# A change to a kernel

A Trainium2 kernel in raw Bass. Each change is traced through the code before it is run; then its result is given, and at the end why.

## The inputs

From the reference program:

~~~python
kernel_name = 'mk_flamingo_gated_d2_seqx_r4_70f2af'
~~~

The reference program's inputs, by name, type and shape:

~~~text
x: float32 [4, 512, 256]
ctx_1024: float32 [4, 64, 256]
mask_1x1xSxS2_ik0: int32 [1, 1, 512, 64]
g_xattn: float32 [2]
g_ffn: float32 [2]
L0_xattn_Wq: float32 [256, 256]
L0_xattn_Wk: float32 [256, 256]
L0_xattn_Wv: float32 [256, 256]
L0_xattn_Wo: float32 [256, 256]
L0_ffn_Wr: float32 [256, 8]
L0_ffn_br: float32 [8]
L0_ffn_W1: float32 [8, 256, 1024]
L0_ffn_b1: float32 [8, 1024]
L0_ffn_W2: float32 [8, 1024, 512]
L0_ffn_b2: float32 [8, 512]
L0_ffn_W3: float32 [8, 512, 256]
L0_ffn_b3: float32 [8, 256]
L1_xattn_Wq_w: float32 [256, 256]
L1_xattn_Wq_b: float32 [256]
L1_xattn_Wk_w: float32 [256, 256]
L1_xattn_Wk_b: float32 [256]
L1_xattn_Wv_w: float32 [256, 256]
L1_xattn_Wv_b: float32 [256]
L1_xattn_Wo_w: float32 [256, 256]
L1_xattn_Wo_b: float32 [256]
L1_ffn_gate_w: float32 [2, 256]
L1_ffn_w1: float32 [2, 256, 1024]
L1_ffn_b1: float32 [2, 1024]
L1_ffn_w2: float32 [2, 1024, 256]
L1_ffn_b2: float32 [2, 256]
L1_ffn_sw1: float32 [256, 1024]
L1_ffn_sb1: float32 [1024]
L1_ffn_sw2: float32 [1024, 256]
L1_ffn_sb2: float32 [256]
~~~

## The kernel

This version passes the check below. Parts that the changes do not touch are left out, as marked.

~~~python
import numpy as np
from contextlib import ExitStack
import concourse.bass as bass
from concourse import mybir
F32 = mybir.dt.float32
F32R = mybir.dt.float32r
BF16 = mybir.dt.bfloat16
I32 = mybir.dt.int32
ALU = mybir.AluOpType
ACT = mybir.ActivationFunctionType
AX = mybir.AxisListType
B, S, D = 4, 512, 256
KEYS = 64
HEADS = 16
HD = D // HEADS
P = 128
T = B * S
NT = T // P
TB = S // P
C = D // P
PAIRS = HEADS // 2
HPC = HEADS // C
E0, F1, F2 = 8, 1024, 512
E1, FH = 2, 1024
M1, M2, MH = F1 // P, F2 // P, FH // P
SLOT = 256
# ... lines 27 to 29 left out
EPS = 1e-5
# ... lines 31 to 37 left out
def f32(ap):
    return ap.bitcast(F32)
def mm3(nc, out, wh, wl, xh, xl, start, stop):
    nc.tensor.matmul(out, wh, xh, start=start, stop=False)
    nc.tensor.matmul(out, wh, xl, start=False, stop=False)
    return nc.tensor.matmul(out, wl, xh, start=False, stop=stop)
def normalise(nc, pool, mv, half, tmp, rstd, shift, step, count):
    def link(ins):
        nonlocal count
        count += 1
        ins.then_inc(step, 1)
        pool.wait_ge(step, count)
    link(nc.gpsimd.tensor_scalar(half, mv[:, :, 1], EPS, -0.5, ALU.add, ALU.mult))
    for _ in range(3):
        link(nc.gpsimd.tensor_tensor(tmp, rstd, rstd, ALU.mult))
        link(nc.gpsimd.tensor_tensor(tmp, tmp, half, ALU.mult))
        link(nc.gpsimd.tensor_scalar(tmp, tmp, 1.5, None, ALU.add))
# ... lines 55 to 72 stand in the diff
    link(nc.vector.tensor_tensor(eq, lg, top[:, :, None].to_broadcast([P, TB, E0]), ALU.is_ge))
    link(nc.vector.tensor_tensor(eq, eq, rank[:, None, :].to_broadcast([P, TB, E0]), ALU.mult))
    link(nc.vector.tensor_reduce(top, eq, AX.X, ALU.max))
    nc.vector.tensor_tensor(oh, eq, top[:, :, None].to_broadcast([P, TB, E0]), ALU.is_ge).then_inc(done, 1)
def rank_rows(nc, out, below, ones, oh, seen, base):
    nc.tensor.matmul(out, below, oh, start=True, stop=False)
    for i in range(1, TB):
        nc.tensor.matmul(out[:, i:TB], ones, oh[:, i - 1:i].to_broadcast([P, TB - i, E0]), start=False, stop=False)
    nc.tensor.matmul(out, ones, seen[:, None, :].to_broadcast([P, TB, E0]), start=False, stop=False)
    return nc.tensor.matmul(out, ones, base[:, None, :].to_broadcast([P, TB, E0]), start=False, stop=True)
# ... lines 83 to 86 left out
def sigmoid_attention(nc, k, io):
# ... lines 88 to 94 left out
    with ctx:
        def sb(name, shape, dt=F32):
            return ctx.enter_context(nc.sbuf_tensor(f"a_{name}", shape, dt))
        def sem(name):
            k["spent"].append(nc.alloc_semaphore(name=f"a_{name}"))
            return k["spent"][-1]
        w_raw, ctx_raw = k["w_raw"], k["ctx_raw"]
        w_hi, w_lo = sb("w_hi", [P, 4, C, D], F32R), sb("w_lo", [P, 4, C, D], F32R)
        kT = sb("kT", [P, C, B, KEYS])
        kz_hi, kz_lo = (sb(n, [P, C, B, PAIRS // C, 2, KEYS], F32R) for n in ("kz_hi", "kz_lo"))
        odd = sb("odd", [P, 2])
        vz = sb("vz", [P, B, PAIRS, 2 * HD])
        ln_st = sb("ln_st", [P, TB, 6])
# ... lines 108 to 114 stand in the diff
        rw = sb("rw", [P, C, E0])
        xrT = sb("xrT", [P, C, S])
        ctx_hi, ctx_lo = (sb(n, [P, C, B, 2, KEYS], F32R) for n in ("ctx_hi", "ctx_lo"))
        br = sb("br", [P, E0])
        prob = sb("prob", [P, PAIRS, S])
# ... lines 120 to 126 left out
        wh_ok, wl_ok, kp_done, kT_ok, odd_ok, kzh_ok, kzl_ok = (
            sem(n) for n in ("wh_ok", "wl_ok", "kp_done", "kT_ok", "odd_ok", "kzh_ok", "kzl_ok"))
        vp_done, vz_ok, vz0, kz0 = sem("vp_done"), sem("vz_ok"), sem("vz0"), sem("kz0")
        wk_ld, n0_ok, rp_ok = sem("wk_ld"), sem("n0_ok"), sem("rp_ok")
        bn_ok, mv_ok, rs_ok, ln_step = sem("bn_ok"), sem("mv_ok"), sem("rs_ok"), sem("ln_step")
        n1_ok, t1_done, th1_ok, tl1_ok = (sem(n) for n in ("n1_ok", "t1_done", "th1_ok", "tl1_ok"))
        n2_ok, t2_done, th2_ok = sem("n2_ok"), sem("t2_done"), sem("th2_ok")
        q_done, qh_ok, ql_ok = sem("q_done"), sem("qh_ok"), sem("ql_ok")
        s_done, p_ok, pv_done, oh_ok, ol_ok = (sem(n) for n in ("s_done", "p_ok", "pv_done", "oh_ok", "ol_ok"))
        y_done, y_used, lg_done, lg_ok = (sem(n) for n in ("y_done", "y_used", "lg_done", "lg_ok"))
# ... lines 137 to 142 left out
        ps = k["ps"]
        block = ctx.enter_context(nc.Block(no_gpsimd_drain=True))
        @block.sync
        def _(sp):
# ... lines 147 to 171 left out
        def _(pool):
            nc.gpsimd.memset(k["ident"][:], 0.0).then_inc(i_ok, 1)
            nc.gpsimd.memset(k["head_rows"][:], 1.0).then_inc(i_ok, 1)
# ... lines 175 to 178 left out
            nc.gpsimd.affine_select(out=k["head_rows"][:], in_=k["head_rows"][:], compare_op=ALU.is_ge, fill=0.0,
                                    base=0, pattern=[[-HD, HPC]], channel_multiplier=1).then_inc(i_ok, 1)
            pool.wait_ge(i_ok, 5)
            nc.gpsimd.affine_select(out=k["head_rows"][:], in_=k["head_rows"][:], compare_op=ALU.is_ge, fill=0.0,
                                    base=HD - 1, pattern=[[HD, HPC]], channel_multiplier=-1).then_inc(mk_ok, 1)
# ... lines 184 to 200 left out
            pool.wait_ge(rs_ok, 1)
            normalised(0, 0, xq, n0_ok, range(HALF, TB))
            nc.gpsimd.memset(vz[:], 0.0).then_inc(vz0, 1)
# ... lines 204 to 233 left out
        def _(act):
            def input_hi(b):
                act.wait_ge(t1_done, b + 1)
                nc.scalar.activation(k["xT_hi"][:, :, b * S:(b + 1) * S], ps[:, 0:2, :], ACT.Copy).then_inc(th1_ok, 1)
            def q_hi(b):
                act.wait_ge(q_done, b + 1)
                if b >= 2:
                    act.wait_ge(s_done, PAIRS * (b - 1))
                nc.scalar.activation(qT_hi[:, b % 2], ps[:, 2:4, :], ACT.Copy).then_inc(qh_ok, 1)
            def sigmoid(b, pairs):
                for j in pairs:
                    n = b * PAIRS + j
                    act.wait_ge(s_done, n + 1)
                    if b:
                        act.wait_ge(pv_done, C * (b - 1) + j // QUADS + 1)
                    nc.scalar.activation(prob[:, j], ps[:, 4 + n % 2, :], ACT.Sigmoid, scale=SCALE).then_inc(p_ok, 1)
            def output_hi(b, c):
                if b and c == 0:
                    act.wait_ge(y_done, TB * b)
                act.wait_ge(pv_done, C * b + c + 1)
                nc.scalar.activation(oT_hi[:, c], ps[:, 6 + c, :], ACT.Copy).then_inc(oh_ok, 1)
            act.wait_ge(i_ok, 5)
            flat = kz_hi[:].rearrange("p c b r a n -> p (c b r a n)").rearrange("p (a n) -> p a n", n=P)
            nc.scalar.activation(flat, k["ident"][:, None, :].to_broadcast([P, KZ // P, P]), ACT.Copy, scale=0.0).then_inc(kz0, 1)
            act.wait_ge(k["ctx_ld"], 16)
            nc.scalar.activation(ctx_hi[:], ctx_raw[:, :, :, None, :].to_broadcast([P, C, B, 2, KEYS]), ACT.Copy).then_inc(ctxh_ok, 1)
            act.wait_ge(wk_ld, 16)
            def weights_hi(w):
                nc.scalar.activation(w_hi[:, w], w_raw[:, w], ACT.Copy).then_inc(wh_ok, 1)
# ... lines 263 to 268 left out
            act.wait_ge(rs_ok, 1)
# ... lines 270 to 279 left out
            nc.scalar.activation(kT[:].rearrange("p c b n -> p c (b n)"), ps[:, 4:6, 0:B * KEYS], ACT.Copy).then_inc(kT_ok, 1)
# ... lines 281 to 283 left out
            def spread(j):
                for a in range(2):
                    r = slice(2 * HD * j, 2 * HD * (j + 1))
                    nc.scalar.activation(kz_hi[r, :, :, j, a, :].rearrange("p c b n -> p (c b) n"),
                                         kT[r].rearrange("p c b n -> p (c b) n"), ACT.Copy, scale=odd[r, a:a + 1]).then_inc(kzh_ok, 1)
# ... lines 289 to 293 left out
            for s in range(B + 1):
# ... lines 295 to 305 left out
                if s == B:
                    act.wait_ge(rs_ok, B + 1)
                    normalised(LAST, B - 1, k["xn"][:, (B - 1) * TB:, :], n2_ok)
                if s >= 1:
                    act.wait_ge(t2_done, s)
                    if s > 1:
                        act.wait_ge(lg_done, s - 1)
                    nc.scalar.activation(xrT[:], ps[:, 0:2, :], ACT.Copy).then_inc(th2_ok, 1)
# ... lines 314 to 318 left out
        def _(dve):
            def statistics(b, kind):
# ... lines 321 to 326 left out
                for i in range(TB):
                    last = nc.vector.bn_aggr(ln_mv[:, q, i, :], ln_st[:, i, :])
                last.then_inc(bn_ok, 1)
                dve.wait_ge(bn_ok, 3 * q + 2)
                nc.vector.tensor_scalar(ln_var[:], ln_mv[:, q, :, 1], EPS, None, ALU.add).then_inc(bn_ok, 1)
                dve.wait_ge(bn_ok, 3 * q + 3)
                nc.vector.tensor_scalar(ln_rstd[:, q].bitcast(I32), ln_var[:].bitcast(I32), -0.5, float(RSQRT_SEED),
# ... lines 334 to 340 stand in the diff
                statistics(b, 0)
            def input_lo(b):
                dve.wait_ge(th1_ok, b + 1)
                nc.vector.tensor_tensor(k["xT_lo"][:, :, b * S:(b + 1) * S], ps[:, 0:2, :],
                                        f32(k["xT_hi"][:, :, b * S:(b + 1) * S]), ALU.subtract).then_inc(tl1_ok, 1)
            def q_lo(b):
                dve.wait_ge(qh_ok, b + 1)
                nc.vector.tensor_tensor(qT_lo[:, b % 2], ps[:, 2:4, :], f32(qT_hi[:, b % 2]), ALU.subtract).then_inc(ql_ok, 1)
# ... lines 349 to 351 left out
            def residual(b):
                if b == 0:
                    dve.wait_ge(tg_ok, 1)
                for i in range(TB):
                    n = b * TB + i
                    dve.wait_ge(y_done, n + 1)
                    nc.vector.scalar_tensor_tensor(out=k["x"][:, n, :], in0=ps[:, 2 + n % 2, 0:D], scalar=k["tg"][:, 0:1],
                                                   in1=k["x"][:, n, :], op0=ALU.mult, op1=ALU.add).then_inc(y_used, 1)
                    dve.wait_ge(y_used, n + 1)
                    last = nc.vector.bn_stats(ln_st[:, i, :], k["x"][:, n, :])
                last.then_inc(bn_ok, 1)
            def logits(b):
                dve.wait_ge(lg_done, b + 1)
                lg = ps[:, 2, 0:TB * E0].rearrange("p (i e) -> p i e", e=E0)
                nc.vector.tensor_tensor(k["lg0"][:, b * TB:(b + 1) * TB, :], lg,
                                        br[:, None, :].to_broadcast([P, TB, E0]), ALU.add).then_inc(lg_ok, 1)
            links = [0]
            def link(ins):
                links[0] += 1
                ins.then_inc(r_link, 1)
                dve.wait_ge(r_link, links[0])
            def choose(b):
                if b == 0:
                    dve.wait_ge(r_ld, 2 * E0 + 2)
                dve.wait_ge(lg_ok, b + 1)
# ... lines 377 to 387 left out
            nc.vector.tensor_reduce(odd[:], k["head_rows"][:].rearrange("p (j a) -> p a j", a=2), AX.X, ALU.add).then_inc(odd_ok, 1)
# ... lines 389 to 397 left out
            def spread_lo(j):
                for a in range(2):
# ... lines 400 to 402 left out
                    nc.vector.scalar_tensor_tensor(out=lo, in0=kT[r].rearrange("p c b n -> p (c b) n"), scalar=odd[r, a:a + 1], in1=f32(hi),
                                                   op0=ALU.mult, op1=ALU.subtract).then_inc(kzl_ok, 1)
# ... lines 405 to 415 left out
            for b in range(B):
                dve.wait_ge(vp_done, C * (b % C + 1))
                src = ps[:, 6 + b % C, b // C * D:(b // C + 1) * D].rearrange("p (j a d) -> p j a d", a=2, d=HD)
# ... lines 419 to 421 left out
                last.then_inc(vz_ok, 1)
# ... lines 423 to 446 left out
        def _(pe):
            def input_T(b):
                if b:
                    pe.wait_ge(n1_ok, b)
                    pe.wait_ge(tl1_ok, b)
                else:
                    pe.wait_ge(n0_ok, 2)
                if b >= 3:
                    pe.wait_ge(th2_ok, b - 2)
                for c in range(C):
                    for i in range(TB):
                        last = nc.tensor.transpose(ps[:, c, i * P:(i + 1) * P], xq[:, i, c * P:(c + 1) * P], k["ident"][:])
                last.then_inc(t1_done, 1)
# ... lines 460 to 483 left out
            def rows_T(b):
# ... lines 485 to 492 left out
                last.then_inc(t2_done, 1)
            def logits(b):
                pe.wait_ge(th2_ok, b + 1)
                pe.wait_ge(c_ld, 32)
                pe.wait_ge(ql_ok, min(b + 3, B))
                pe.wait_ge(y_used, TB * (b + 1))
# ... lines 499 to 503 left out
            def scores(b, pairs):
                for j in pairs:
                    n = b * PAIRS + j
                    c, r = divmod(j, QUADS)
                    if n >= 2:
                        pe.wait_ge(p_ok, n - 1)
                    if n < QUADS:
                        pe.wait_ge(kzl_ok, 2 * r + 2)
                    hi, lo = (t[:, c, b, r].rearrange("p a n -> p (a n)") for t in (kz_hi, kz_lo))
                    mm3(nc, ps[:, 4 + n % 2, :], hi, lo, qT_hi[:, b % 2, c], qT_lo[:, b % 2, c], True, True).then_inc(s_done, 1)
            def weighted(b, c):
                pe.wait_ge(p_ok, b * PAIRS + (c + 1) * QUADS)
                if b == 0:
                    pe.wait_ge(vz_ok, B)
                if b:
                    pe.wait_ge(ol_ok, C * (b - 1) + c + 1)
                for j in range(QUADS):
                    last = nc.tensor.matmul(ps[2 * HD * j:2 * HD * (j + 1), 6 + c, :], vz[:, b, c * QUADS + j, :],
                                            prob[:, c * QUADS + j, :], start=True, stop=True)
                last.then_inc(pv_done, 1)
# ... lines 524 to 542 left out
            for b in (0, 2, 1, 3):
# ... lines 544 to 546 left out
                last.then_inc(vp_done, 1)
            pe.wait_ge(kT_ok, 1)
            pe.wait_ge(ql_ok, 1)
            for s in range(B + 1):
# ... lines 551 to 561 left out
                if 2 <= s < B:
                    pe.wait_ge(tl1_ok, min(s + 2, B))
# ... lines 564 to 573 left out
                if s < B:
                    pe.wait_ge(ql_ok, min(s + 2, B))
                    if s >= 1:
                        pe.wait_ge(lg_ok, s)
                    project(s)
                if s + 2 < B:
                    input_T(s + 2)
def softmax_attention(nc, k, io):
    NORMS = [(0, 0), (1, 0), (2, 0), (3, 0), (0, 1), (1, 1), (2, 1), (3, 1)]
    NTH = {n: i for i, n in enumerate(NORMS)}
    TICKS = NT + 2 * TB + 3
# ... lines 585 to 591 stand in the diff
            return ctx.enter_context(nc.sbuf_tensor(f"s_{name}", shape, dt))
        def sem(name):
            return ctx.enter_context(nc.semaphore(f"s_{name}"))
        kz_hi, kz_lo, vz, w_raw = k["kz_hi"], k["kz_lo"], k["vz"], k["w_raw"]
# ... lines 596 to 602 stand in the diff
        oT_hi, oT_lo = sb("oT_hi", [P, C, S], F32R), sb("oT_lo", [P, C, S], F32R)
        bq, bo = sb("bq", [P, C]), sb("bo", [P, D])
        bo_hi, bo_lo, ones_r = sb("bo_hi", [P, D], F32R), sb("bo_lo", [P, D], F32R), sb("ones_r", [P, P], F32R)
        rw, rw_hi, rw_lo = sb("rw", [P, C, E1]), sb("rw_hi", [P, C, E1], F32R), sb("rw_lo", [P, C, E1], F32R)
        mask_i, cap = sb("mask_i", [P, TB, KEYS], I32), sb("cap", [P, TB, KEYS])
        sc = sb("sc", [P, 3, HEADS, KEYS])
        top = sb("top", [P, 2, HEADS])
        pT = sb("pT", [P, PAIRS, S])
# ... lines 611 to 617 left out
        bn_ok, mv_ok, rs_ok, ln_step = sem("bn_ok"), sem("mv_ok"), sem("rs_ok"), sem("ln_step")
        n1_ok, t1_done, th1_ok, tl1_ok = (sem(n) for n in ("n1_ok", "t1_done", "th1_ok", "tl1_ok"))
        n2_ok, t2_done, th2_ok, tl2_ok = (sem(n) for n in ("n2_ok", "t2_done", "th2_ok", "tl2_ok"))
        q_done, qh_ok, ql_ok = sem("q_done"), sem("qh_ok"), sem("ql_ok")
        s_done, cl_ok, mx_ok, sub_ok, p_ok, den_ok, sum_ok, nm_ok = (
            sem(n) for n in ("s_done", "cl_ok", "mx_ok", "sub_ok", "p_ok", "den_ok", "sum_ok", "nm_ok"))
        pt_done, pc_ok, pv_done, oh_ok, ol_ok = (sem(n) for n in ("pt_done", "pc_ok", "pv_done", "oh_ok", "ol_ok"))
        y_done, y_used, lg_done, lg_ok = (sem(n) for n in ("y_done", "y_used", "lg_done", "lg_ok"))
        fb_ld, f1_ld, f2_ld = sem("fb_ld"), [sem(f"f1_ld{h}") for h in range(2)], [sem(f"f2_ld{h}") for h in range(2)]
        f1h_ok, f1l_ok, f2h_ok, f2l_ok = (sem(n) for n in ("f1h_ok", "f1l_ok", "f2h_ok", "f2l_ok"))
        u_hb, u_relu, u_hh, u_hl, u_y, u_used = (sem(n) for n in ("u_hb", "u_relu", "u_hh", "u_hl", "u_y", "u_used"))
        WQ, WO = range(2)
        ps = k["ps"]
        kb_ld, ctxh_ok, ctxl_ok, kwh_ok, kwl_ok, kp_done, kT_ok, kzh_ok, kzl_ok, vp_done, vz_ok = (
            sem(n) for n in ("kb_ld", "ctxh_ok", "ctxl_ok", "kwh_ok", "kwl_ok", "kp_done", "kT_ok", "kzh_ok", "kzl_ok",
                             "vp_done", "vz_ok"))
        kTh_ok, kTl_ok = sem("kTh_ok"), sem("kTl_ok")
# ... lines 635 to 641 stand in the diff
        def value_rows(b):
            return ps[:, 4 + b % 2, b // 2 * D:(b // 2 + 1) * D]
        def by_head(t):
            return t.rearrange("p (m n) -> p m n", n=KEYS)
        CLD = 16 * 3
        sw1_hi, sw1_lo, sw2_hi, sw2_lo = k["sw1_hi"], k["sw1_lo"], k["sw2_hi"], k["sw2_lo"]
        block = ctx.enter_context(nc.Block(no_gpsimd_drain=True))
        @block.sync
        def _(sp):
            sp.dma_start(bk[:], io["bk"]).then_inc(kb_ld, 16)
            sp.dma_start(bv[:], io["bv"]).then_inc(kb_ld, 16)
# ... lines 653 to 659 left out
            for h in range(2):
                sp.dma_start(f32(sw1_lo(h)), k["fw"][0, E1, :, h * FH:(h + 1) * FH]).then_inc(f1_ld[h], 16)
            sp.wait_ge(s_done, NT // 2)
            for h in range(2):
                sp.dma_start(f32(sw2_lo(h)), k["fw"][1, E1, :, h * FH:(h + 1) * FH]).then_inc(f2_ld[h], 16)
        @block.gpsimd
        def _(pool):
            def gather(b):
# ... lines 668 to 683 stand in the diff
                    nc.gpsimd.tensor_tensor(sc[:, n % 3], sc[:, n % 3], top[:, n % 2, :, None].to_broadcast([P, HEADS, KEYS]),
                                            ALU.subtract).then_inc(sub_ok, 1)
                if 1 <= n < NT + 1:
                    pool.wait_ge(sum_ok, n)
                    nc.gpsimd.tensor_tensor(sc[:, (n - 1) % 3], sc[:, (n - 1) % 3],
                                            rden[:, (n - 1) % 2, :, None].to_broadcast([P, HEADS, KEYS]), ALU.mult).then_inc(nm_ok, 1)
# ... lines 690 to 692 left out
                if n in W1_AT:
                    h = W1_AT.index(n)
                    pool.wait_ge(f1h_ok, h + 1)
                    nc.gpsimd.tensor_tensor(sw1_lo(h), f32(sw1_lo(h)), f32(sw1_hi(h)), ALU.subtract).then_inc(f1l_ok, 1)
# ... lines 697 to 700 left out
        def _(act):
            def norm(b, kind, out, done):
                q = NTH[b, kind]
                act.wait_ge(rs_ok, q + 1)
# ... lines 705 to 708 left out
            def norm_1(b):
                if b:
                    act.wait_ge(t1_done, b)
                norm(b, 0, xq, n1_ok)
            def transposed_hi(b, done, ok):
                act.wait_ge(done, b + 1)
                nc.scalar.activation(k["xT_hi"][:, :, b * S:(b + 1) * S], ps[:, 0:2, :], ACT.Copy).then_inc(ok, 1)
# ... lines 716 to 722 left out
            def hidden(u):
                for m in range(MH):
# ... lines 725 to 728 left out
                    nc.scalar.activation(u32[:, m % TB, :], ps[:, 6 + m % 2, 0:SLOT], ACT.Relu,
                                         bias=k["fb1"][:, E1 * MH + m:E1 * MH + m + 1]).then_inc(u_relu, 1)
            nc.scalar.activation(ctx_hi, k["ctx_raw"][:, :, :, None, :].to_broadcast([P, C, B, 2, KEYS]), ACT.Copy).then_inc(ctxh_ok, 1)
            act.wait_ge(k["wa_ld"], 32)
            for w in range(2):
                nc.scalar.activation(kw_hi[:, w], w_raw[:, w], ACT.Copy).then_inc(kwh_ok, 1)
            for w in range(2):
                nc.scalar.activation(w_hi[:, w], w_raw[:, 2 + w], ACT.Copy).then_inc(wh_ok, 1)
            act.wait_ge(kp_done, 1)
            act.wait_ge(kb_ld, 32)
            for m in range(C):
                last = nc.scalar.activation(kT.rearrange("p (b c n) -> p b c n", b=B, c=C)[:, :, m, :],
                                            ps[:, 2 + m, 0:B * KEYS].rearrange("p (b n) -> p b n", b=B), ACT.Identity, bias=bk[:, m:m + 1])
            last.then_inc(kT_ok, 1)
            act.wait_ge(kT_ok, 1)
            nc.scalar.activation(kT_hi.bitcast(F32R), kT, ACT.Copy).then_inc(kTh_ok, 1)
            act.wait_ge(kTh_ok, 1)
            for h in range(HPC):
# ... lines 747 to 755 stand in the diff
                if r == 1 and b + 1 < B:
                    q_hi(b + 1)
                if r == 3 and 0 <= b - 1 < B:
                    act.wait_ge(pv_done, b)
                    if b >= 2:
                        act.wait_ge(y_done, b - 1)
                    nc.scalar.activation(oT_hi[:], ps[:, 2:4, :], ACT.Copy).then_inc(oh_ok, 1)
# ... lines 763 to 768 stand in the diff
                        act.wait_ge(pv_done, (n - 2) // TB)
# ... lines 770 to 783 stand in the diff
                    transposed_hi(b + 2, t1_done, th1_ok)
                if n == NT:
                    act.wait_ge(s_done, NT)
                    for h in range(2):
                        act.wait_ge(f2_ld[h], 16)
                        nc.scalar.activation(sw2_hi(h), f32(sw2_lo(h)), ACT.Copy).then_inc(f2h_ok, 1)
# ... lines 790 to 792 left out
        def _(dve):
            def statistics(b, kind):
# ... lines 795 to 799 left out
                for i in range(TB):
                    last = nc.vector.bn_aggr(ln_mv[:, q, i, :], ln_st[:, i, :])
                last.then_inc(bn_ok, 1)
                dve.wait_ge(bn_ok, 3 * q + 2)
                nc.vector.tensor_scalar(ln_var[:], ln_mv[:, q, :, 1], EPS, None, ALU.add).then_inc(bn_ok, 1)
                dve.wait_ge(bn_ok, 3 * q + 3)
# ... lines 806 to 812 stand in the diff
                xb = k["x"][:, b * TB:(b + 1) * TB, :]
                nc.vector.scalar_tensor_tensor(out=xb, in0=k["xn"][:, b * TB:(b + 1) * TB, :], scalar=k["tg"][:, 2:3],
                                               in1=xb, op0=ALU.mult, op1=ALU.add).then_inc(xa_ok, 1)
                if b == 0:
                    dve.wait_ge(kTh_ok, 1)
                    nc.vector.tensor_tensor(kT_lo, kT, kT_hi, ALU.subtract).then_inc(kTl_ok, 1)
                dve.wait_ge(xa_ok, b + 1)
                statistics(b, 0)
            def transposed_lo(b, th, tl):
                dve.wait_ge(th, b + 1)
                nc.vector.tensor_tensor(k["xT_lo"][:, :, b * S:(b + 1) * S], ps[:, 0:2, :],
                                        f32(k["xT_hi"][:, :, b * S:(b + 1) * S]), ALU.subtract).then_inc(tl, 1)
            def q_lo(b):
# ... lines 826 to 829 left out
                last.then_inc(ql_ok, 1)
            def bounded(n):
# ... lines 832 to 840 left out
                nc.vector.tensor_reduce(top[:, n % 2], sc[:, n % 3], AX.X, ALU.max).then_inc(mx_ok, 1)
            def reciprocals(n):
# ... lines 843 to 845 left out
                nc.vector.tensor_reduce(den[:, n % 2], sc[:, n % 3], AX.X, ALU.add).then_inc(den_ok, 1)
                dve.wait_ge(den_ok, n + 1)
                nc.vector.reciprocal(rden[:, n % 2], den[:, n % 2]).then_inc(sum_ok, 1)
            def residual(b):
                dve.wait_ge(y_done, b + 1)
                xb = k["x"][:, b * TB:(b + 1) * TB, :]
                nc.vector.scalar_tensor_tensor(out=xb, in0=ps[:, 0:2, :].rearrange("p a (t d) -> p (a t) d", d=D), scalar=k["tg"][:, 1:2],
                                               in1=xb, op0=ALU.mult, op1=ALU.add).then_inc(y_used, 1)
                dve.wait_ge(y_used, b + 1)
# ... lines 855 to 861 stand in the diff
                for m in range(MH):
                    q = u * MH + m
                    dve.wait_ge(u_relu, q + 1)
# ... lines 865 to 874 left out
            nc.vector.tensor_tensor(ctx_lo.rearrange("p c b t n -> p (c b) t n"),
                                    k["ctx_raw"][:].rearrange("p c b n -> p (c b) n")[:, :, None, :].to_broadcast([P, C * B, 2, KEYS]),
                                    f32(ctx_hi.rearrange("p c b t n -> p (c b) t n")), ALU.subtract).then_inc(ctxl_ok, 1)
            for w in range(2):
                dve.wait_ge(kwh_ok, w + 1)
                nc.vector.tensor_tensor(kw_lo[:, w], w_raw[:, w], f32(kw_hi[:, w]), ALU.subtract).then_inc(kwl_ok, 1)
# ... lines 881 to 896 stand in the diff
            nc.vector.memset(cap[:, 0, :], 1.0).then_inc(cst_ok, 1)
            dve.wait_ge(cst_ok, 3)
            nc.vector.tensor_tensor(rw_lo[:], rw[:], f32(rw_hi[:]), ALU.subtract).then_inc(cst_ok, 1)
            nc.vector.tensor_tensor(bo_lo[:], bo[:], f32(bo_hi[:]), ALU.subtract).then_inc(cst_ok, 1)
            nc.vector.tensor_copy(ones_r[:].rearrange("p (a n) -> p a n", a=2), cap[:, 0:1, :].to_broadcast([P, 2, KEYS])).then_inc(cst_ok, 1)
            dve.wait_ge(cst_ok, 6)
# ... lines 903 to 912 stand in the diff
                if n < NT:
# ... lines 914 to 926 stand in the diff
                    if 0 <= b - 2 < B:
                        residual(b - 2)
# ... lines 929 to 931 left out
                if r == 3:
                    if b + 2 < B:
                        transposed_lo(b + 2, th1_ok, tl1_ok)
# ... lines 935 to 940 stand in the diff
                    add_shared(SECOND[n - 1])
        @block.tensor
        def _(pe):
            def input_T(b):
                pe.wait_ge(n1_ok, b + 1)
                if b:
                    pe.wait_ge(tl1_ok, b)
                for c in range(C):
                    for i in range(TB):
                        last = nc.tensor.transpose(ps[:, c, i * P:(i + 1) * P], xq[:, i, c * P:(c + 1) * P], k["ident"][:])
                last.then_inc(t1_done, 1)
            def q_proj(b):
                pe.wait_ge(tl1_ok, b + 1)
                pe.wait_ge(wl_ok, WQ + 1)
                if b:
                    pe.wait_ge(ql_ok, b)
                if b >= 3:
                    pe.wait_ge(ol_ok, b - 2)
                for m in range(C):
                    for c in range(C):
                        w = slice(m * P, (m + 1) * P)
                        last = mm3(nc, ps[:, 2 + m, :], w_hi[:, WQ, c, w], w_lo[:, WQ, c, w],
                                   k["xT_hi"][:, c, b * S:(b + 1) * S], k["xT_lo"][:, c, b * S:(b + 1) * S], c == 0, c == C - 1)
                last.then_inc(q_done, 1)
# ... lines 965 to 970 stand in the diff
                t = slice(i * P, (i + 1) * P)
                for c in range(C):
                    last = mm3(nc, ps[:, 6 + c, :], qT_hi[:, b % 2, c, t], qT_lo[:, b % 2, c, t],
                               kz_hi[:, b, c, :], kz_lo[:, b, c, :], True, True)
                last.then_inc(s_done, 1)
            def probs_T(n):
                if n == 0:
                    pe.wait_ge(vz_ok, B)
                pe.wait_ge(nm_ok, n + 1)
                if n:
                    pe.wait_ge(pc_ok, n)
                for j in range(PAIRS):
# ... lines 983 to 995 stand in the diff
                for i in range(TB):
                    o, t = ps[:, i // 2, (i % 2) * D:(i % 2 + 1) * D], slice(i * P, (i + 1) * P)
                    for c in range(C):
                        mm3(nc, o, oT_hi[:, c, t], oT_lo[:, c, t], w_hi[:, WO, c, :], w_lo[:, WO, c, :], c == 0, False)
# ... lines 1000 to 1002 left out
            def rows_T(b):
# ... lines 1004 to 1007 left out
                last.then_inc(t2_done, 1)
            def logits(b):
                pe.wait_ge(tl2_ok, b + 1)
# ... lines 1011 to 1017 stand in the diff
                pe.wait_ge(tl2_ok, u * SLOT // S + 1)
                pe.wait_ge(f1l_ok, 2)
                t = slice(u * SLOT, (u + 1) * SLOT)
                for m in range(MH):
# ... lines 1022 to 1026 left out
                    w = slice(m * P, (m + 1) * P)
# ... lines 1028 to 1031 left out
            def second_layer(u):
                pe.wait_ge(f2l_ok, 2)
                for t in range(HALVES):
                    if u:
                        pe.wait_ge(u_used, HALVES * (u - 1) + t + 1)
                    else:
                        pe.wait_ge(pc_ok, NT)
# ... lines 1039 to 1048 left out
            for m in range(C):
                for c in range(C):
                    w = slice(m * P, (m + 1) * P)
                    last = mm3(nc, ps[:, 2 + m, 0:B * KEYS], kw_hi[:, 0, c, w], kw_lo[:, 0, c, w],
# ... lines 1053 to 1055 left out
            for b in range(B):
                for c in range(C):
                    last = mm3(nc, value_rows(b), ctx_hi[:, c, b].rearrange("p t n -> p (t n)"),
                               ctx_lo[:, c, b].rearrange("p t n -> p (t n)"), kw_hi[:, 1, c, :], kw_lo[:, 1, c, :], c == 0, c == C - 1)
                last.then_inc(vp_done, 1)
# ... lines 1061 to 1078 stand in the diff
                        q_proj(b + 1)
                    if 0 <= b - 2 < B:
                        pe.wait_ge(tl1_ok, min(b + 2, B))
                        if b >= 3:
# ... lines 1083 to 1089 stand in the diff
                        pe.wait_ge(y_used, b - 1)
                    if b >= 3:
                        pe.wait_ge(lg_ok, b - 2)
                    input_T(b + 2)
                if r == 3 and 0 <= b - 2 < B:
                    pe.wait_ge(tl1_ok, min(b + 3, B))
                    pe.wait_ge(y_used, b - 1)
                    if b >= 3:
                        pe.wait_ge(lg_ok, b - 2)
# ... lines 1099 to 1107 left out
def routing_steps(nc, k, L, sb, sem):
# ... lines 1109 to 1122 left out
    step = sb("step", [P, T // SLOT])
# ... lines 1124 to 1132 left out
        sem(n) for n in ("r_chain", "consts", "oh_ok", "pre_ok", "pos_ok", "scat", "meta_ok"))
    if L:
        exp_step = sem("exp_step")
    ps = k["ps"]
    def on_pool(pool, meanwhile):
        for e in range(E):
            nc.gpsimd.memset(rank[:, e:e + 1], float(E - e)).then_inc(consts, 1)
        for j in range(T // SLOT):
            nc.gpsimd.memset(step[:, j:j + 1], float(j * SLOT)).then_inc(consts, 1)
# ... lines 1142 to 1158 left out
    def on_dve(dve, between=lambda step: None):
        chain = [0]
        def link(ins):
            chain[0] += 1
            ins.then_inc(chain_s, 1)
            dve.wait_ge(chain_s, chain[0])
# ... lines 1165 to 1171 left out
        if L:
            link(nc.vector.tensor_reduce(top[:], lg[:], AX.X, ALU.max))
            nc.vector.tensor_tensor(eq[:], lg[:], top[:, :, None].to_broadcast([P, NT, E]), ALU.subtract).then_inc(exp_step, 1)
# ... lines 1175 to 1189 left out
        link(nc.vector.scalar_tensor_tensor(out=word[:], in0=ends[:, 1:E + 1], scalar=float(1 << BITS), in1=ends[:, 0:E],
                                            op0=ALU.mult, op1=ALU.add))
        link(nc.vector.scalar_tensor_tensor(out=word[:], in0=seen[:, 0:E], scalar=float(1 << 2 * BITS), in1=word[:],
                                            op0=ALU.mult, op1=ALU.add))
# ... lines 1194 to 1217 left out
def experts_phase(nc, k, io):
    BL = M1 + M2
    ctx = ExitStack()
    with ctx:
        def sb(name, shape, dt=F32):
            return ctx.enter_context(nc.sbuf_tensor(f"e_{name}", shape, dt))
        def sem(name):
            return ctx.enter_context(nc.semaphore(f"e_{name}"))
# ... lines 1226 to 1248 left out
        gelu_ok, hh_ok, hl_ok, y_done, y_used = (sem(n) for n in ("gelu_ok", "hh_ok", "hl_ok", "y_done", "y_used"))
        ps, meta, xs, ys = k["ps"], k["meta0"], k["xs0"], k["ys0"]
        vz = k["vz"]
        LAST, UNITS = B - 1, T // SLOT
# ... lines 1253 to 1255 left out
        step, over = sb("r_step", [P, UNITS]), sb("r_over", [P, E0, UNITS])
        slots, some, ends, seen, ones, word = (sb(n, [P, w]) for n, w in (
            ("r_slots", E0), ("r_some", E0), ("r_ends", E0 + 1), ("r_prior", E0 + 1), ("r_ones", E0), ("r_word", E0)))
        spare, count = sb("r_spare", [P, E0]), sb("r_count", [P, SLOTS0 + 1])
# ... lines 1260 to 1262 left out
        after, gone = sb("r_after", [P, NT, E0]), sb("r_gone", [P, NT])
# ... lines 1264 to 1268 left out
        def _(sp):
# ... lines 1270 to 1289 left out
        def _(pool):
# ... lines 1291 to 1339 left out
        def _(act):
# ... lines 1341 to 1386 left out
        def _(dve):
# ... lines 1388 to 1418 left out
            def link(ins):
                nonlocal links
                links += 1
                ins.then_inc(r_link, 1)
                dve.wait_ge(r_link, links)
# ... lines 1424 to 1484 left out
        def _(pe):
# ... lines 1486 to 1535 left out
def last_ffn_phase(nc, k, io, out):
    FF = E1 + 1
    UNITS = T // SLOT
    PB = UNITS // B
    ctx = ExitStack()
    with ctx:
        def sb(name, shape, dt=F32):
            return ctx.enter_context(nc.sbuf_tensor(f"f_{name}", shape, dt))
        def sem(name):
            return ctx.enter_context(nc.semaphore(f"f_{name}"))
# ... lines 1546 to 1579 left out
        relu_ok, hh_ok, hl_ok, y_done, y_used = (sem(n) for n in ("relu_ok", "hh_ok", "hl_ok", "y_done", "y_used"))
        ps, meta, xs, ys = k["ps"], k["meta1"], k["xs1"], k["ys1"]
# ... lines 1582 to 1588 left out
        def _(sp):
# ... lines 1590 to 1600 left out
        def _(pool):
# ... lines 1602 to 1610 left out
            for e in range(E1):
                n0, n1, _ = slots_of(nc, pool, meta, e, SLOTS1)
# ... lines 1613 to 1627 left out
        def _(act):
# ... lines 1629 to 1648 left out
            for e in range(E1):
                n0, n1, _ = slots_of(nc, act, meta, e, SLOTS1)
# ... lines 1651 to 1658 left out
        def _(dve):
            chain = [0]
            def link(ins):
                chain[0] += 1
                ins.then_inc(chain_s, 1)
                dve.wait_ge(chain_s, chain[0])
# ... lines 1665 to 1712 left out
            for e in range(E1):
                n0, n1, _ = slots_of(nc, dve, meta, e, SLOTS1)
# ... lines 1715 to 1736 left out
        def _(pe):
# ... lines 1738 to 1777 left out
            for e in range(E1):
                n0, n1, _ = slots_of(nc, pe, meta, e, SLOTS1)
# ... lines 1780 to 1786 left out
def build(nc, io, out):
    ctx = ExitStack()
    with ctx:
        def sb(name, shape, dt=F32):
            return ctx.enter_context(nc.sbuf_tensor(name, shape, dt))
        k = {
            "ps": ctx.enter_context(nc.psum_tensor("psum", [P, 8, 512], F32)),
# ... lines 1794 to 1796 left out
            "head_rows": sb("head_rows", [P, HPC]),
# ... lines 1798 to 1819 left out
            k["xT_hi"], k["xT_lo"] = isb("xT_hi_0", [P, C, T], F32R), isb("xT_lo_0", [P, C, T], F32R)
            sigmoid_attention(nc, k, io)
        k["kz_hi"], k["kz_lo"] = (sb(n, [P, B, C, HPC * KEYS], F32R) for n in ("kz_hi", "kz_lo"))
        k["vz"] = sb("vz", [P, B, PAIRS, 2 * HD])
        experts_phase(nc, k, io)
        k["xT_hi"], k["xT_lo"] = sb("xT_hi_1", [P, C, T], F32R), sb("xT_lo_1", [P, C, T], F32R)
        k["fb1"] = sb("fb1", [P, (E1 + 1) * MH])
        sw1_hi, sw1_lo = sb("sw1_hi", [P, C, FH], F32R), sb("sw1_lo", [P, C, FH], F32R)
# ... lines 1828 to 1879 left out
~~~

## The check

Each version is built for the chip and then run in the instruction-level simulator with its race detector on. The run must end, and the outputs must be finite and agree with the reference within bounds. A version can fail by a data race, a semaphore race, a deadlock, NaN or inf, wrong values, a read of memory that it has not written, or a refusal by the build. The simulator fills memory that was never written with NaN and refuses most reads of bytes that still belong to an earlier tile.

## Change 1, to the kernel above

~~~diff
--- before.py
+++ after.py
@@ -55,18 +55,20 @@
         link(nc.gpsimd.tensor_tensor(rstd, tmp, rstd, ALU.mult))
     link(nc.gpsimd.tensor_tensor(shift, mv[:, :, 0], rstd, ALU.mult))
     return nc.gpsimd.tensor_scalar(shift, shift, -1.0, None, ALU.mult), count
-def normalise_on_vector(nc, dve, mv, half, tmp, rstd, shift, step, q):
-    count = 10 * q
+def normalise_on_vector(nc, dve, mv, var, tmp, rstd, shift, step, q):
+    count = 7 * q
     def link(ins):
         nonlocal count
         count += 1
         ins.then_inc(step, 1)
         dve.wait_ge(step, count)
-    link(nc.vector.tensor_scalar(half, mv[:, :, 1], EPS, -0.5, ALU.add, ALU.mult))
-    for _ in range(3):
-        link(nc.vector.tensor_tensor(tmp, rstd, rstd, ALU.mult))
-        link(nc.vector.tensor_tensor(tmp, tmp, half, ALU.mult))
-        link(nc.vector.scalar_tensor_tensor(out=rstd, in0=tmp, scalar=1.5, in1=rstd, op0=ALU.add, op1=ALU.mult))
+    link(nc.vector.tensor_tensor(tmp, rstd, rstd, ALU.mult))
+    link(nc.vector.tensor_tensor(tmp, tmp, var, ALU.mult))
+    link(nc.vector.scalar_tensor_tensor(out=tmp, in0=tmp, scalar=-10.0 / 3.0, in1=tmp, op0=ALU.add, op1=ALU.mult))
+    link(nc.vector.scalar_tensor_tensor(out=rstd, in0=tmp, scalar=5.0, in1=rstd, op0=ALU.add, op1=ALU.mult))
+    link(nc.vector.scalar_tensor_tensor(out=tmp, in0=rstd, scalar=-27.0 / 1024.0, in1=rstd, op0=ALU.mult, op1=ALU.mult))
+    link(nc.vector.tensor_tensor(tmp, tmp, var, ALU.mult))
+    link(nc.vector.scalar_tensor_tensor(out=rstd, in0=tmp, scalar=9.0 / 16.0, in1=rstd, op0=ALU.add, op1=ALU.mult))
     return nc.vector.scalar_tensor_tensor(out=shift, in0=mv[:, :, 0], scalar=-1.0, in1=rstd, op0=ALU.mult, op1=ALU.mult)
 def first_choice(nc, lg, top, eq, rank, oh, link, done):
     link(nc.vector.tensor_reduce(top, lg, AX.X, ALU.max))
@@ -108,7 +110,7 @@
         ln_mv = sb("ln_mv", [P, len(NORMS), TB, 2])
         ln_var, ln_half, ln_tmp = (sb(n, [P, TB]) for n in ("ln_var", "ln_half", "ln_tmp"))
         ln_rstd, ln_shift = sb("ln_rstd", [P, len(NORMS), TB]), sb("ln_shift", [P, len(NORMS), TB])
-        last_half, last_tmp, last_step = sb("last_half", [P, TB]), sb("last_tmp", [P, TB]), sem("last_step")
+        last_tmp, last_step = sb("last_tmp", [P, TB]), sem("last_step")
         xq = sb("xq", [P, TB, D])
         qT_hi, qT_lo = sb("qT_hi", [P, 2, C, S], F32R), sb("qT_lo", [P, 2, C, S], F32R)
         oT_hi, oT_lo = sb("oT_hi", [P, C, S], F32R), sb("oT_lo", [P, C, S], F32R)
@@ -334,7 +336,7 @@
                                         ALU.mult, ALU.add).then_inc(mv_ok, 1)
                 dve.wait_ge(mv_ok, q + 1)
                 if kind or not b:
-                    normalise_on_vector(nc, dve, ln_mv[:, q], last_half[:], last_tmp[:], ln_rstd[:, q], ln_shift[:, q], last_step,
+                    normalise_on_vector(nc, dve, ln_mv[:, q], ln_var[:], last_tmp[:], ln_rstd[:, q], ln_shift[:, q], last_step,
                                         b + kind).then_inc(rs_ok, 1)
             def norm_1(b):
                 dve.wait_ge(x_ld[b], 16)
@@ -585,7 +587,9 @@
     FIRST = {NT: 0, NT + 3: 1, NT + 6: 2}
     SECOND = {NT + 1: 0, NT + 5: 1, NT + 7: 2}
     assert len(FIRST) == DRAIN_UNITS
-    W1_AT = [6, 10]
+    W1_AT = [12, 15]
+    ROWS_AT = {NT - TB: 0, NT: 1, NT + 3: 2, NT + 2 * TB - 1: 3}
+    LOGITS = [0, 2, 2, 2]
     ctx = ExitStack()
     with ctx:
         def sb(name, shape, dt=F32):
@@ -596,7 +600,7 @@
         w_hi, w_lo = sb("w_hi", [P, 2, C, D], F32R), sb("w_lo", [P, 2, C, D], F32R)
         ln_st = sb("ln_st", [P, TB, 6])
         ln_mv = sb("ln_mv", [P, len(NORMS), TB, 2])
-        ln_var, ln_half, ln_tmp = (sb(n, [P, TB]) for n in ("ln_var", "ln_half", "ln_tmp"))
+        ln_var, ln_tmp = (sb(n, [P, TB]) for n in ("ln_var", "ln_tmp"))
         ln_rstd, ln_shift = sb("ln_rstd", [P, len(NORMS), TB]), sb("ln_shift", [P, len(NORMS), TB])
         xq = sb("xq", [P, TB, D])
         qT_hi, qT_lo = sb("qT_hi", [P, 2, C, S], F32R), sb("qT_lo", [P, 2, C, S], F32R)
@@ -635,7 +639,7 @@
         bk, bv = sb("bk", [P, C]), sb("bv", [P, D])
         ctx_hi, ctx_lo = (k[n][:, 0, T // 2:].rearrange("p (c b t n) -> p c b t n", c=C, b=B, t=2) for n in ("xT_hi", "xT_lo"))
         kw_hi, kw_lo = (k[n][:, 1, T // 2:].rearrange("p (w c d) -> p w c d", w=2, c=C) for n in ("xT_hi", "xT_lo"))
-        plain = sc[:].rearrange("p a h n -> p (a h n)")
+        plain = pT[:].rearrange("p j n -> p (j n)")
         kT, kT_hi, kT_lo = (plain[:, a * B * C * KEYS:(a + 1) * B * C * KEYS] for a in range(3))
         def of_head(t, h):
             return t[:, :, :, h * KEYS:(h + 1) * KEYS].rearrange("p b c n -> p (b c) n")
@@ -668,16 +672,22 @@
                 for t in range(b * TB, (b + 1) * TB):
                     pool.indirect_dma_start(out=k["xn"][:, t, :], out_offset=None, in_=k["ys0"],
                                             in_offset=bass.IndirectOffsetOnAxis(ap=k["back0"][:, t:t + 1], axis=0)).then_inc(yg_ok[b], 16)
+            def spread(b):
+                for c in range(C):
+                    last = nc.gpsimd.tensor_tensor(kz_lo[:, b, c].rearrange("p (h n) -> p h n", n=KEYS),
+                                                   by_head(kT_lo)[:, b * C + c:b * C + c + 1, :].to_broadcast([P, HPC, KEYS]),
+                                                   k["head_rows"][:, :, None].to_broadcast([P, HPC, KEYS]), ALU.mult)
+                last.then_inc(kzl_ok, 1)
             nc.gpsimd.memset(bo[:], 0.0).then_inc(bo0, 1)
             gather(0)
             pool.wait_ge(yg_ok[0], 16 * TB)
             gather(1)
+            pool.wait_ge(kTl_ok, 1)
+            spread(0)
             pool.wait_ge(yg_ok[1], 16 * TB)
-            pool.wait_ge(kTl_ok, 1)
-            for h in range(HPC):
-                nc.gpsimd.tensor_tensor(of_head(kz_lo, h), by_head(kT_lo), k["head_rows"][:, h:h + 1, None].to_broadcast([P, B * C, KEYS]),
-                                        ALU.mult).then_inc(kzl_ok, 1)
             gather(2)
+            for b in range(1, B):
+                spread(b)
             for n in range(NT + 1):
                 if n < NT:
                     pool.wait_ge(mx_ok, n + 1)
@@ -747,9 +757,12 @@
                 nc.scalar.activation(of_head(kz_hi, h), by_head(kT_hi), ACT.Copy, scale=k["head_rows"][:, h:h + 1]).then_inc(kzh_ok, 1)
             norm_1(0)
             transposed_hi(0, t1_done, th1_ok)
+            norm_1(1)
+            for h in range(2):
+                act.wait_ge(f1_ld[h], 16)
+                nc.scalar.activation(sw1_hi(h), f32(sw1_lo(h)), ACT.Copy).then_inc(f1h_ok, 1)
             act.wait_ge(fb_ld, 32)
             q_hi(0)
-            norm_1(1)
             transposed_hi(1, t1_done, th1_ok)
             for n in range(TICKS):
                 b, r = divmod(n, TB)
@@ -763,6 +776,8 @@
                 if 1 <= n < NT + 1:
                     act.wait_ge(sub_ok, n)
                     nc.scalar.activation(sc[:, (n - 1) % 3], sc[:, (n - 1) % 3], ACT.Exp, scale=SCALE).then_inc(p_ok, 1)
+                if n in ROWS_AT:
+                    transposed_hi(ROWS_AT[n], t2_done, th2_ok)
                 if 2 <= n < NT + 2:
                     act.wait_ge(pt_done, n - 1)
                     if (n - 2) % TB == 0 and n > 2:
@@ -770,14 +785,8 @@
                     i = (n - 2) % TB
                     nc.scalar.activation(pT[:, :, i * P:(i + 1) * P], ps[:, 4:6, :].rearrange("p a (j q) -> p (a j) q", q=P),
                                          ACT.Copy).then_inc(pc_ok, 1)
-                if r == 0 and 0 <= b - 3 < B:
-                    transposed_hi(b - 3, t2_done, th2_ok)
                 if r == 1 and b + 2 < B:
                     norm_1(b + 2)
-                if n + 2 in W1_AT:
-                    h = W1_AT.index(n + 2)
-                    act.wait_ge(f1_ld[h], 16)
-                    nc.scalar.activation(sw1_hi(h), f32(sw1_lo(h)), ACT.Copy).then_inc(f1h_ok, 1)
                 if r == 2 and 0 <= b - 2 < B:
                     norm(b - 2, 1, k["xn"][:, (b - 2) * TB:(b - 1) * TB, :], n2_ok)
                 if r == 3 and b + 2 < B:
@@ -806,7 +815,7 @@
                 nc.vector.tensor_scalar(ln_rstd[:, q].bitcast(I32), ln_var[:].bitcast(I32), -0.5, float(RSQRT_SEED),
                                         ALU.mult, ALU.add).then_inc(mv_ok, 1)
                 dve.wait_ge(mv_ok, q + 1)
-                normalise_on_vector(nc, dve, ln_mv[:, q], ln_half[:], ln_tmp[:], ln_rstd[:, q], ln_shift[:, q], ln_step, q).then_inc(rs_ok, 1)
+                normalise_on_vector(nc, dve, ln_mv[:, q], ln_var[:], ln_tmp[:], ln_rstd[:, q], ln_shift[:, q], ln_step, q).then_inc(rs_ok, 1)
                 dve.wait_ge(rs_ok, q + 1)
             def norm_1(b):
                 dve.wait_ge(yg_ok[b], 16 * TB)
@@ -855,7 +864,7 @@
             def logits(b):
                 dve.wait_ge(lg_done, b + 1)
                 nc.vector.tensor_copy(k["lg1"][:, b * TB:(b + 1) * TB, :],
-                                      ps[:, 0, 0:TB * E1].rearrange("p (i e) -> p i e", e=E1)).then_inc(lg_ok, 1)
+                                      ps[:, LOGITS[b], 0:TB * E1].rearrange("p (i e) -> p i e", e=E1)).then_inc(lg_ok, 1)
             def hidden(u):
                 if u:
                     dve.wait_ge(u_y, HALVES * u)
@@ -881,16 +890,6 @@
             for w in range(2):
                 dve.wait_ge(wh_ok, w + 1)
                 nc.vector.tensor_tensor(w_lo[:, w], w_raw[:, 2 + w], f32(w_hi[:, w]), ALU.subtract).then_inc(wl_ok, 1)
-            norm_1(0)
-            dve.wait_ge(kb_ld, 32)
-            dve.wait_ge(vp_done, B)
-            for b in range(B):
-                src = value_rows(b).rearrange("p (j a d) -> p j a d", a=2, d=HD)
-                for a in range(2):
-                    r = slice(a * KEYS, (a + 1) * KEYS)
-                    last = nc.vector.tensor_tensor(vz[r, b, :, a * HD:(a + 1) * HD], src[r, :, a, :],
-                                                   bv[r, :].rearrange("p (j a d) -> p j a d", a=2, d=HD)[:, :, a, :], ALU.add)
-                last.then_inc(vz_ok, 1)
             dve.wait_ge(c_ld, CLD)
             nc.vector.tensor_copy(rw_hi[:], rw[:]).then_inc(cst_ok, 1)
             nc.vector.tensor_copy(bo_hi[:], bo[:]).then_inc(cst_ok, 1)
@@ -903,10 +902,22 @@
             nc.vector.tensor_scalar(cap[:], mask_i[:], 0.0, HUGE - MASKED, ALU.not_equal, ALU.mult).then_inc(cap_ok, 1)
             dve.wait_ge(cap_ok, 1)
             nc.vector.tensor_scalar(cap[:], cap[:], MASKED, None, ALU.add).then_inc(cap_ok, 1)
+            norm_1(0)
+            norm_1(1)
             transposed_lo(0, th1_ok, tl1_ok)
-            norm_1(1)
+            dve.wait_ge(kb_ld, 32)
+            dve.wait_ge(vp_done, B)
+            for b in range(B):
+                src = value_rows(b).rearrange("p (j a d) -> p j a d", a=2, d=HD)
+                for a in range(2):
+                    r = slice(a * KEYS, (a + 1) * KEYS)
+                    last = nc.vector.tensor_tensor(vz[r, b, :, a * HD:(a + 1) * HD], src[r, :, a, :],
+                                                   bv[r, :].rearrange("p (j a d) -> p j a d", a=2, d=HD)[:, :, a, :], ALU.add)
+                last.then_inc(vz_ok, 1)
             dve.wait_ge(fb_ld, 32)
             q_lo(0)
+            transposed_lo(1, th1_ok, tl1_ok)
+            norm_1(2)
             dve.wait_ge(cap_ok, 2)
             for n in range(TICKS):
                 b, r = divmod(n, TB)
@@ -914,13 +925,8 @@
                     bounded(n)
                 if 1 <= n < NT + 1:
                     reciprocals(n - 1)
-                if n == 0:
-                    transposed_lo(1, th1_ok, tl1_ok)
-                if r == 0:
-                    if 0 <= b - 3 < B:
-                        transposed_lo(b - 3, th2_ok, tl2_ok)
-                    if b + 2 < B:
-                        norm_1(b + 2)
+                if r == 0 and 1 <= b < B - 2:
+                    norm_1(b + 2)
                 if r == 1:
                     if b + 1 < B:
                         q_lo(b + 1)
@@ -935,6 +941,8 @@
                     if 0 <= b - 1 < B:
                         dve.wait_ge(oh_ok, b)
                         nc.vector.tensor_tensor(oT_lo[:], ps[:, 2:4, :], f32(oT_hi[:]), ALU.subtract).then_inc(ol_ok, 1)
+                if n in ROWS_AT:
+                    transposed_lo(ROWS_AT[n], th2_ok, tl2_ok)
                 if n in FIRST:
                     hidden(FIRST[n])
                 if n - 1 in SECOND:
@@ -965,6 +973,7 @@
             def scores(n):
                 b, i = divmod(n, TB)
                 if i == 0:
+                    pe.wait_ge(kzl_ok, b + 1)
                     pe.wait_ge(ql_ok, b + 1)
                 if n:
                     pe.wait_ge(cl_ok, n)
@@ -983,13 +992,15 @@
                     last = nc.tensor.transpose(ps[:, 4 + j // 4, (j % 4) * P:(j % 4 + 1) * P],
                                                sc[:, n % 3, 2 * j:2 * j + 2, :].rearrange("p h n -> p (h n)"), k["ident"][:])
                 last.then_inc(pt_done, 1)
-            def weighted(b):
-                pe.wait_ge(pc_ok, TB * (b + 1))
-                pe.wait_ge(ql_ok, min(b + 3, B))
-                for j in range(PAIRS):
+            def weighted(b, c):
+                if c == 0:
+                    pe.wait_ge(pc_ok, TB * (b + 1))
+                    pe.wait_ge(ql_ok, min(b + 3, B))
+                for j in range(c * PAIRS // C, (c + 1) * PAIRS // C):
                     r, c = 2 * HD * (j % 4), j // 4
                     last = nc.tensor.matmul(ps[r:r + 2 * HD, 2 + c, :], vz[:, b, j, :], pT[:, j, :], start=True, stop=True)
-                last.then_inc(pv_done, 1)
+                if c == C - 1:
+                    last.then_inc(pv_done, 1)
             def project(b):
                 pe.wait_ge(ol_ok, b + 1)
                 pe.wait_ge(wl_ok, WO + 1)
@@ -1011,7 +1022,7 @@
                 for i in range(TB):
                     t = slice(b * S + i * P, b * S + (i + 1) * P)
                     for c in range(C):
-                        last = mm3(nc, ps[:, 0, i * E1:(i + 1) * E1], k["xT_hi"][:, c, t], k["xT_lo"][:, c, t],
+                        last = mm3(nc, ps[:, LOGITS[b], i * E1:(i + 1) * E1], k["xT_hi"][:, c, t], k["xT_lo"][:, c, t],
                                    rw_hi[:, c, :], rw_lo[:, c, :], c == 0, c == C - 1)
                 last.then_inc(lg_done, 1)
             def first_layer(u):
@@ -1061,18 +1072,22 @@
             input_T(0)
             pe.wait_ge(kT_ok, 1)
             q_proj(0)
+            input_T(1)
             pe.wait_ge(cst_ok, 6)
             pe.wait_ge(kzh_ok, HPC)
-            pe.wait_ge(kzl_ok, HPC)
             scores(0)
-            input_T(1)
             for n in range(TICKS):
                 b, r = divmod(n, TB)
                 if r == 2 and 0 <= b - 1 < B:
-                    weighted(b - 1)
+                    if b == B:
+                        pe.wait_ge(lg_ok, b - 2)
+                    weighted(b - 1, 0)
+                    if n + 1 < NT:
+                        scores(n + 1)
+                    weighted(b - 1, 1)
                 if 2 <= n < NT + 2:
                     probs_T(n - 2)
-                if n + 1 < NT:
+                if n + 1 < NT and not (r == 2 and 0 <= b - 1 < B):
                     scores(n + 1)
                 if r == 0:
                     if b + 1 < B:
@@ -1083,7 +1098,8 @@
                             pe.wait_ge(tl2_ok, b - 2)
                         project(b - 2)
                 if r == 1 and 0 <= b - 3 < B:
-                    pe.wait_ge(y_used, min(b - 1, B))
+                    if b == 3:
+                        pe.wait_ge(y_used, b - 1)
                     logits(b - 3)
                 if r == 2 and b + 2 < B:
                     if b >= 2:
~~~

### Trace

1. The hunks, in order.
- `normalise_on_vector`: takes `var` in place of `half`, seven linked steps, `count = 7 * q`.
- Sigmoid: `last_half` removed; the call passes `ln_var`.
- Softmax tables: `W1_AT=[12,15]`, `ROWS_AT={12:0,16:1,19:2,23:3}`, `LOGITS=[0,2,2,2]`; `ln_half` removed.
- `plain`: `kT`, `kT_hi`, `kT_lo` move from `sc` to `pT`.
- Pool: `spread(b)` gives one `kzl_ok` per batch, with `spread(1..3)` after `gather(2)`.
- ACT: `norm_1(1)` and the `sw1_hi` copies go before the ticks; row copies follow `ROWS_AT`.
- DVE: constants first, `norm_1(0)`, `norm_1(1)`, `vz` later, `transposed_lo(1)` and `norm_1(2)` before the ticks, rows by `ROWS_AT`, logits bank by `LOGITS`.
- PE: `scores` waits `kzl_ok`, `weighted` split in halves around `scores(n+1)`, `input_T(1)` before `scores(0)`, waits changed around logits.

2. Arithmetic of the normalisation. Let a = var·y². The first three steps give (a − 10/3)·a, and the fourth gives y1 = y(5 − 10a/3 + a²), which at a=1 is 8/3. The usual third-order factor is 3/8 of that, so y1 = (8/3)y', with y' the refined root. Then −27/1024 · 64/9 = −3/16, so `tmp` is −(3/16)a'. Adding 9/16 and multiplying by (8/3)y' gives (1.5 − 0.5a')y', a Newton step. A seed error of 3.5% becomes about 1e-4, then about 1.5e-8. The seed constant is left out, but it fed the old Newton steps too.

3. Counts and hazards there. There are seven `link` calls, then an unlinked `shift` carrying `rs_ok`. In softmax q runs 0..7 in the order of `NORMS`: `norm_1` 0, 1, 2 before the ticks, 3 at n=4, then kind 1. In sigmoid the index `b + kind` runs 0, 1, 2, 3, 4. `ln_var` is written under a `bn_ok` increment and `dve.wait_ge(bn_ok, 3 * q + 3)` precedes its read. Its last read is itself linked, so the next overwrite is ordered.

4. `kT` on `pT`. The three pieces take 3·512 = 1536 of 4096 elements. `kT_lo` is flat 1024..1535, which is j=2, and batch b is columns 128b..128b+127 of it. The first overwrite is ACT at n=2 (columns 0..127), batch 0. PE's `scores(0)` waits `kzl_ok` 1, so that chain holds. At n=3 batch 1 is overwritten: is `spread(1)` finished? The copy waits `pt_done` 2, then `nm_ok` 2, a Pool instruction after all the spreads. Pool's queue is FIFO per core and an instruction completes only when all eight cores are done, as the Trainium skill's GPSIMD page says. Each core therefore finished its share of the spreads, and the overwrite is ordered. `kT` is read by DVE before `kTl_ok`; `kT_hi` is read by DVE likewise and by ACT itself before `kzh_ok`.

5. `spread(b)` operands. `by_head(kT_lo)` has m = b·C+c, matching the layout (b c n) in which `kT` is written. Output `kz_lo[:, b, c]` is [P,512], viewed as [P,8,64]; `head_rows[:, :, None]` is [P,8,1]. Every element of `kz_lo` is written, in SBUF. `scores` at i=0 waits 1, 2, 3, 4, which four increments meet. The c=0 half is covered by the increment on c=1 on the same per-core argument.

6. Start-up cycle check. DVE reaches `norm_1(1)` needing `yg_ok[1]`, which Pool issues with only `yg_ok[0]` before it. Pool then waits `kTl_ok`, which DVE issued inside `norm_1(0)`. `norm_1(2)` needs `gather(2)`, after `spread(0)` and the wait on `yg_ok[1]`; both are free. PE: `input_T(0)`, `q_proj(0)` needs `tl1_ok` 1 from DVE, after `norm_1(1)`; `input_T(1)` needs `n1_ok` 2 from ACT, which comes after `transposed_hi(0)`. ACT then waits `f1_ld`; the loads stand in SP before its `s_done` wait, though lines 653 to 659 are left out. `q_hi(0)` precedes `q_lo(0)`, then `transposed_lo(1)`. No cycle is found.

7. Banks at start-up. `input_T(1)` writes banks 0 and 1 after `tl1_ok` 1, with the DVE read done. `vz` is read from banks 4 and 5 later than before; `probs_T(0)` waits `vz_ok` B. `input_T(2)` at n=2 still needs `tl1_ok` 2, so the moved `transposed_lo(1)` is covered.

8. `weighted(b, c)`. The loop rebinds `c`. For c=0, j=0..3 gives j//4=0; for c=1, j=4..7 gives 1. The closing `if c == C - 1` therefore fires once, on the second half. At n=6: half 0, `scores(7)` waits `cl_ok` 7 from DVE `bounded(6)`, half 1, `probs_T(4)`. Could `bounded(6)` need `probs_T(4)`? Its slot is 6%3=0, last used by row 3, whose transpose ran at PE n=5. `scores(n+1)` is excluded from its usual place under the same condition, so it issues once. ACT's `pT` overwrite waits `pv_done` after both halves.

9. Logits in bank 2. At n=13 `logits(0)` uses bank 0, after `y_used` 2. At n=17 `logits(1)` uses bank 2: the last readers are `oT_hi`/`oT_lo` of batch 2, and `project(2)` at n=16 waited `ol_ok` 3. `weighted(3)` at n=18 waits `lg_ok` 2. At n=21 `logits(2)`: `project(3)` at n=20 waited `ol_ok` 4. At n=25 `logits(3)`: PE at n=23 (b=5) waited `lg_ok` 3. Bank 0 after `logits(0)`: the n=15 block waits `lg_ok` 1 ahead of `rows_T(1)`. Every reuse has its wait.

10. `ROWS_AT` 19 and 23. `rows_T(b-2)` sits in the r==3 block, so `t2_done` 3 comes at PE n=19. It needs `y_used` 3, `lg_ok` 2 and the norm that ACT issues at n=18, all before ACT and DVE reach the n=19 row copies. DVE first does `oT_lo(3)`, whose `oh_ok` 4 follows `pv_done` 4 from n=18. `FIRST[19]` work must follow `rows_T(2)` on PE; those calls lie in the left-out lines 1099 to 1107, after the printed waits. At n=23, `rows_T(3)` needs `y_used` 4 and `lg_ok` 3, both from earlier ticks. `project(3)` at n=20 waits `tl2_ok` 3, now from DVE n=19; `logits(3)` at n=25 follows n=23.

11. `W1_AT` 12 and 15. Both lie inside Pool's `range(NT + 1)`; `f1h_ok` 1 and 2 are long met, and `first_layer(0)` at n=16 waits `f1l_ok` 2. `sw1_hi` is allocated as its own tensor, so the early copy lands on nothing live.

12. Weighing. No printed line leaves an access unordered or a wait unmet. The riskiest new access is the `pT` overwrite of `kT_lo` columns that `spread(1..3)` read; it closes by Pool's own order ahead of `.then_inc(nm_ok, 1)`, with `pe.wait_ge(nm_ok, n + 1)`. Next is bank 2 for logits, closed by `pe.wait_ge(lg_ok, b - 2)` before `weighted(3)`. The remaining doubt is in the left-out SP lines and the DVE logits placement. The forecast is a pass.

Verdict before the run: it passes the check (chance of passing: 82 in 100).

### Result

The version passed the check. It also gave the right result on a Trainium2 chip.

## Why change 1 passed

A near version failed with a data race:

~~~text
RaceCondition: Single-core race (core 0)
WRITE(s_sc) without proper synchronization with prior op READ(s_sc) which is Pool instruction #221, but this WRITE is only synchronized with Pool instructions through #216.
Prior Instruction I-2801 :  PL TensorTensor out=[dt.float32r@kz_lo_set+1024:[[4096, 128], [1, 512]]] in=[dt.float32@s_sc_set+1152:[[3072, 128], [0, 8], [1, 64]], dt.float32@head_rows_set:[[8, 128], [1, 8], [0, 64]]] op=AluOpType.mult 
[cut]
~~~

From that version to this one:

~~~diff
--- before.py
+++ after.py
@@ -640,5 +640,5 @@
         ctx_hi, ctx_lo = (k[n][:, 0, T // 2:].rearrange("p (c b t n) -> p c b t n", c=C, b=B, t=2) for n in ("xT_hi", "xT_lo"))
         kw_hi, kw_lo = (k[n][:, 1, T // 2:].rearrange("p (w c d) -> p w c d", w=2, c=C) for n in ("xT_hi", "xT_lo"))
-        plain = sc[:].rearrange("p a h n -> p (a h n)")
+        plain = pT[:].rearrange("p j n -> p (j n)")
         kT, kT_hi, kT_lo = (plain[:, a * B * C * KEYS:(a + 1) * B * C * KEYS] for a in range(3))
         def of_head(t, h):
~~~

The fragile place is where `kT_lo` lives while Pool's `spread(1)` to `spread(3)` still read it. The change lets `scores(0)` start after `pe.wait_ge(kzl_ok, b + 1)`, that is 1, instead of after `HPC` increments.

In the near version `plain` is `sc`. Each `sc` slot holds 1024 elements, so `kT_lo` (1024..1535) fills the front of slot 1. The message's read at `s_sc_set+1152` is 1024 + 128, row m=2, batch 1, c=0; its output `kz_lo_set+1024` agrees. The racing write is likely DVE's in `bounded(1)`, whose body is left out. It is ordered only through #216. That fits the last instruction of `spread(0)`, with the four gathers of `gather(2)` between it and #221.

With `plain = pT[:]...` the first overwriter is ACT's `pT` copy at n=2. It waits `pt_done`; `probs_T(0)` waits `pe.wait_ge(nm_ok, n + 1)`; and Pool issues `nm_ok` after every `spread`. The rule is in the Trainium skill's GPSIMD page: each core takes its instructions in order, and an instruction completes only when all eight are done. `nm_ok` therefore covers all spreads. In the kernel before the change, `pe.wait_ge(kzl_ok, HPC)` before `scores(0)` protected `sc`.

The trace in hindsight. The forecast was right. Step 4 decided it: it followed the overwrite of `kT_lo` back through `pt_done` and `nm_ok` to Pool's order after the spreads. The recount holds for the 1536 of 4096 elements, the factor −3/16, the seven links and the logits ticks 13, 17, 21 and 25.

Step 6 (the `f1_ld` loads), step 8 (the increment in `bounded`), step 10 (`FIRST[19]`) and step 11 (`first_layer(0)` at n=16) lean partly on left-out lines, and step 2 on an unseen seed constant. The simulator pass settles these doubts for the checker, and the chip run gave right values.

To carry over. When one wait for all pieces of a producer is split into a wait per piece, find the first overwrite of the producer's source buffer and check that its chain of waits reaches the last piece, not only the first.
